# A change to a kernel

A Trainium2 kernel in raw Bass. Each change is traced through the code before it is run; then its result is given, and at the end why.

## The inputs

From the reference program:

~~~python
kernel_name = 'mk_macaron_d1_jaxref_r8_6e96cd'
~~~

The reference program's inputs, by name, type and shape:

~~~text
L0_attn_x: float32 [4, 1024, 256]
L0_attn_WQ: float32 [2048, 256]
L0_attn_bQ: float32 [2048]
L0_attn_WK: float32 [512, 256]
L0_attn_bK: float32 [512]
L0_attn_WV: float32 [512, 256]
L0_attn_bV: float32 [512]
L0_attn_proj: float32 [2048, 256]
L0_ffn_w_gate_router: float32 [8, 256]
L0_ffn_w_gate_proj: float32 [8, 96, 256]
L0_ffn_w_up_proj: float32 [8, 96, 256]
L0_ffn_w_down_proj: float32 [8, 256, 96]
~~~

## The kernel

This version passes the check below. Parts that the changes do not touch are left out, as marked.

~~~python
from contextlib import ExitStack
import numpy as np
import concourse.bass as bass
from concourse import mybir
F32 = mybir.dt.float32
F32R = mybir.dt.float32r
BF16 = mybir.dt.bfloat16
U32 = mybir.dt.uint32
ALU = mybir.AluOpType
ACT = mybir.ActivationFunctionType
AX = mybir.AxisListType
P = 128
B, T, D = 4, 1024, 256
KD = D // P
TILES = B * T // P
E, FE = 8, 96
F = E * FE
FB = F // P
CT = 4
CN = CT * P
CHUNKS = TILES // CT
HS, NH, NG = 128, 16, 4
R = NH // NG
QT = T // P
EPS = 1e-5
MASKED = -3.0e38
def need(eng, sem, value):
    if isinstance(value, int) and value <= 0:
        return
    eng.wait_ge(sem, value)
class Chain:
    def __init__(self, nc, eng, sem, base, spare):
        self.nc, self.eng, self.sem, self.base, self.spare, self.n = nc, eng, sem, base, spare, 0
# ... lines 34 to 43 left out
def as_f32(ap):
    return ap.bitcast(F32)
def prep_buffers(sb):
    return {
        "stats": sb("stats", [P, CT, 6]), "mv": sb("mv", [P, CT, 2]), "veps": sb("veps", [P, CT]),
        "rstd": sb("rstd", [P, CT]), "xn": sb("xn", [P, CT, D]),
        "xt_hi": sb("xt_hi", [P, 2, KD, CN], F32R), "xt_lo": sb("xt_lo", [P, 2, KD, CN], F32R),
# ... lines 51 to 53 left out
        "prob": sb("prob", [P, CT, 2]), "one1": sb("one1", [P, CT, E]), "one2": sb("one2", [P, CT, E]),
        "wtok": sb("wtok", [P, CT, E]), "wsp": sb("wsp", [P, CT, 2, E], F32R),
        "wt": sb("wt", [2 * E, 2, CN], F32R),
# ... lines 57 to 63 stand in the diff
        self.xt_made, self.xt_hi_done, self.xt_lo_done = sem("xt_made"), sem("xt_hi_done"), sem("xt_lo_done")
        self.lg_made, self.lg_t_done, self.lg_tok_made = sem("lg_made"), sem("lg_t_done"), sem("lg_tok_made")
        self.gap_done, self.th_done, self.wsp_done = sem("gap_done"), sem("th_done"), sem("wsp_done")
        self.wt_made, self.wt_done = sem("wt_made"), sem("wt_done")
        self.vstep, self.pstep = sem("vstep"), sem("pstep")
    def rstd_of(self, pool, c):
        nc, buf = self.nc, self.buf
        pool.wait_ge(self.stats_done, c + 1)
        nc.gpsimd.tensor_tensor(buf["veps"][:, :], buf["mv"][:, :, 1], self.consts["eps"][:, :],
                                ALU.add).then_inc(self.pstep, 1)
        pool.wait_ge(self.pstep, c + 1)
        nc.gpsimd.tensor_tensor(buf["rstd"][:, :], buf["veps"][:, :], self.consts["mhalf"][:, :],
                                ALU.pow).then_inc(self.rstd_done, 1)
    def xt_high(self, act, c, par, k, bank):
        act.wait_ge(self.xt_made, KD * c + k + 1)
        self.nc.scalar.activation(self.buf["xt_hi"][:, par, k, :], bank, ACT.Copy).then_inc(self.xt_hi_done, 1)
    def logits_out(self, act, c, bank):
        act.wait_ge(self.lg_made, c + 1)
        self.nc.scalar.activation(self.buf["lg_t"][:, :], bank[0:2 * E, :], ACT.Copy).then_inc(self.lg_t_done, 1)
# ... lines 83 to 88 left out
    def statistics(self, dve, c):
        nc, buf = self.nc, self.buf
        if self.x_in is not None:
            dve.wait_ge(self.x_in, 16 * (c + 1))
        chain = Chain(nc, dve, self.vstep, self.VSTEPS * c, buf["spare"][:, :])
        for k in range(CT):
            chain.link(nc.vector.bn_stats(buf["stats"][:, k, :], self.x[:, c * CT + k, :]))
        chain.settle_first()
        for k in range(CT):
            last = nc.vector.bn_aggr(buf["mv"][:, k, :], buf["stats"][:, k, :])
        last.then_inc(self.stats_done, 1)
    def normalise(self, dve, c):
        buf = self.buf
        dve.wait_ge(self.rstd_done, c + 1)
        need(dve, self.xt_made, KD * c)
        for k in range(CT):
            last = self.nc.vector.tensor_scalar(buf["xn"][:, k, :], self.x[:, c * CT + k, :], buf["mv"][:, k, 0:1],
                                                buf["rstd"][:, k:k + 1], ALU.subtract, ALU.mult)
        last.then_inc(self.xn_done, 1)
    def xt_low(self, dve, c, par, k, bank):
        dve.wait_ge(self.xt_hi_done, KD * c + k + 1)
        self.nc.vector.tensor_tensor(self.buf["xt_lo"][:, par, k, :], bank, as_f32(self.buf["xt_hi"][:, par, k, :]),
                                     ALU.subtract).then_inc(self.xt_lo_done, 1)
    def top_two(self, dve, c, bank):
        nc, buf = self.nc, self.buf
# ... lines 114 to 134 left out
    def token_weights(self, dve, c):
        nc, buf = self.nc, self.buf
# ... lines 137 to 153 left out
    def transposes(self, pe, c, k, bank):
        pe.wait_ge(self.xn_done, c + 1)
        if k > 0:
            pe.wait_ge(self.xt_lo_done, KD * c + k)
        for t in range(CT):
            last = self.nc.tensor.transpose(bank[:, t * P:(t + 1) * P], self.buf["xn"][:, t, k * P:(k + 1) * P],
                                            self.consts["ident"][:, :])
        last.then_inc(self.xt_made, 1)
    def logits(self, pe, c, par, bank):
        pe.wait_ge(self.xt_lo_done, KD * (c + 1))
        terms = [(k, self.buf[xt]) for xt in ("xt_hi", "xt_lo") for k in range(KD)]
        for i, (k, xt) in enumerate(terms):
            last = self.nc.tensor.matmul(bank[0:2 * E, :], self.w["rt"][:, k, :], xt[:, par, k, :],
                                         start=i == 0, stop=i == len(terms) - 1)
        last.then_inc(self.lg_made, 1)
    def logits_by_token(self, pe, c, bank):
        pe.wait_ge(self.lg_t_done, c + 1)
        for t in range(CT):
            last = self.nc.tensor.matmul(bank[:, t * E:(t + 1) * E], self.buf["lg_t"][:, t * P:(t + 1) * P],
                                         self.consts["pair"][:, :], start=True, stop=True)
        last.then_inc(self.lg_tok_made, 1)
    def weights_by_feature(self, pe, c, bank):
        pe.wait_ge(self.wsp_done, c + 1)
        for t in range(CT):
            last = self.nc.tensor.transpose(bank[0:2 * E, t * P:(t + 1) * P],
# ... lines 179 to 185 stand in the diff
            return ctx.enter_context(nc.sbuf_tensor(f"{name}_{n}", shape, dt))
        def sem(n):
            return ctx.enter_context(nc.semaphore(f"{name}_{n}"))
        xt_hi, xt_lo, wt = prep.buf["xt_hi"], prep.buf["xt_lo"], prep.buf["wt"]
        sg = sb("sg", [P, 2, CN])
# ... lines 191 to 196 left out
        wb_ps, dn_ps, misc_ps = banks["q"][0][:, :], [banks["q"][1], banks["q"][2]], banks["q"][3][:, :]
        gate_made, up_made, wb_made = sem("gate_made"), sem("up_made"), sem("wb_made")
        silu_done, gu_done, hid_done = sem("silu_done"), sem("gu_done"), sem("hid_done")
        hi_done, lo_done = sem("hi_done"), sem("lo_done")
        dn_made, dn_free = sem("dn_made"), sem("dn_free")
        block = ctx.enter_context(nc.Block())
        if load is not None:
# ... lines 204 to 207 left out
            x_in = prep.x_in
# ... lines 209 to 213 left out
        if load is not None or store is not None:
            @block.sync
            def _(sp):
                if load is not None:
                    sp.dma_start(ident[:, :], load["ident"]).then_inc(id_in, 16)
                    for c in range(CHUNKS):
                        sp.dma_start(x[:, c * CT:(c + 1) * CT, :], load["x"][:, c * CT:(c + 1) * CT, :]).then_inc(x_in, 16)
                        sp.wait_ge(x_in, 16 * (c + 1))
                    for n in ("ident_b", "mask_b"):
                        sp.dma_start(consts[n][:, :], load[n]).then_inc(att_in, 16)
                    for n in ("wq", "wk", "wv", "proj", "bq", "bk", "bv"):
                        sp.dma_start(load["attn"][n][0], load["attn"][n][1]).then_inc(att_in, 16)
                    sp.wait_ge(wsplit, GU_READY)
                    for i, n in enumerate(("wq", "proj")):
                        if i:
                            sp.wait_ge(folded, R - 1)
# ... lines 230 to 240 stand in the diff
                pool.wait_ge(small_in, 16 * 6)
                prep.rstd_of(pool, 0)
            with pool.Fori(1, CHUNKS) as c:
                prep.rstd_of(pool, c)
            if load is not None:
                pool.wait_ge(att_in, 16 * 9)
                for i, total in enumerate((load["attn"]["wq"][0], load["attn"]["proj"][0])):
                    flat = total.rearrange("p g d -> p (g d)")
                    pool.wait_ge(rep_in[i], 16 * (R - 1))
                    for r in range(R - 1):
                        nc.gpsimd.tensor_tensor(flat, flat, repeats[r], ALU.add).then_inc(folded, 1)
                        pool.wait_ge(folded, i * (R - 1) + r + 1)
                bq = load["attn"]["bq"][0]
# ... lines 254 to 259 stand in the diff
                for k in range(KD):
                    act.dma_start(raw_gu[:, k, 0:F], load["w_gate"][:, k, :]).then_inc(gu_in, 16)
                    act.dma_start(raw_gu[:, k, F:2 * F], load["w_up"][:, k, :]).then_inc(gu_in, 16)
                act.dma_start(raw_rt[:, :, :], load["w_router"]).then_inc(small_in, 16)
                act.dma_start(raw_sel[:, :, :], load["sel"]).then_inc(small_in, 16)
                act.dma_start(pair[:, :], load["pair"]).then_inc(small_in, 16)
                act.dma_start(iota[:, :], load["iota"]).then_inc(small_in, 16)
                act.dma_start(consts["eps"][:, :], load["eps"]).then_inc(small_in, 16)
                act.dma_start(consts["mhalf"][:, :], load["mhalf"]).then_inc(small_in, 16)
                act.dma_start(raw_dn[:, :, :], load["w_down"]).then_inc(dn_in, 16)
            def silu(c, fb):
# ... lines 271 to 273 left out
                nc.scalar.activation(sg[:, fb % 2, :], gate_ps[fb % 2], ACT.Silu).then_inc(silu_done, 1)
            def hi(c, par, fb):
                act.wait_ge(hid_done, c * FB + fb + 1)
# ... lines 277 to 313 left out
        def _(dve):
# ... lines 315 to 329 left out
            def low(c, par, fb):
                n = c * FB + fb
                dve.wait_ge(hi_done, n + 1)
                nc.vector.tensor_tensor(h_lo[:, par, fb, :], hid[:, fb % 2, :], as_f32(h_hi[:, par, fb, :]),
                                        ALU.subtract).then_inc(lo_done, 1)
            def residual(c, k):
                dve.wait_ge(dn_made, CT * c + k + 1)
                nc.vector.tensor_tensor(x[:, c * CT + k, :], dn_ps[k % 2][:, 0:D], x[:, c * CT + k, :],
                                        ALU.add).then_inc(dn_free, 1)
            def chunk(c, par, first, last):
# ... lines 340 to 345 left out
                if not last:
                    prep.normalise(dve, c + 1)
                gate_up(c, 1)
                low(c, par, 0)
# ... lines 350 to 356 stand in the diff
                gate_up(c, 2)
                weigh(c, 2)
                gate_up(c, 3)
# ... lines 360 to 371 left out
            nc.vector.memset(prep.buf["spare"][:, :], 0.0).then_inc(dn_free, 2)
            if load is not None:
                prep.statistics(dve, 0)
                prep.normalise(dve, 0)
                dve.wait_ge(gu_in, 16 * 2 * KD)
# ... lines 377 to 387 left out
            with dve.Fori(0, (CHUNKS - 2) // 2) as j:
                chunk(2 * j + 1, 1, False, False)
                chunk(2 * j + 2, 0, False, False)
# ... lines 391 to 397 stand in the diff
        def _(pe):
            def product(out, block_of, par):
                terms = [(k, a, b) for a, b in split_terms("gu_hi", "gu_lo", xt_hi, xt_lo) for k in range(KD)]
                for i, (k, a, b) in enumerate(terms):
# ... lines 402 to 404 left out
            def gate(c, par, fb):
                need(pe, silu_done, c * FB + fb - 1)
                product(gate_ps[fb % 2], slice(fb * P, (fb + 1) * P), par).then_inc(gate_made, 1)
            def up(c, par, fb):
                need(pe, gu_done, c * FB + fb - 1)
                product(up_ps[fb % 2], slice(F + fb * P, F + (fb + 1) * P), par).then_inc(up_made, 1)
# ... lines 411 to 415 left out
            def down(c, par, t):
                if t == 0:
                    pe.wait_ge(lo_done, FB * (c + 1))
                    if load is not None and isinstance(c, int) and c == 0:
                        pe.wait_ge(wsplit, DN_READY)
                pe.wait_ge(dn_free, CT * c + t + 1)
# ... lines 422 to 428 left out
                up(c, par, fb)
                weight(c, par, fb)
            def chunk(c, par, first, last):
# ... lines 432 to 438 stand in the diff
                hidden(c, par, 2)
                if not last:
                    prep.logits(pe, c + 1, 1 - par, misc_ps)
# ... lines 442 to 448 left out
            if load is not None:
# ... lines 450 to 455 left out
                prep.logits_by_token(pe, 0, misc_ps)
                prep.weights_by_feature(pe, 0, misc_ps)
            chunk(0, 0, True, False)
            with pe.Fori(0, (CHUNKS - 2) // 2) as j:
                chunk(2 * j + 1, 1, False, False)
# ... lines 461 to 472 stand in the diff
    VW = D + 2
    def __init__(self, nc, aw, banks, sb, sem):
        self.nc, self.aw, self.banks = nc, aw, banks
        VW = self.VW
        self.a_hi, self.a_lo = sb("a_hi", [P, KD, D], F32R), sb("a_lo", [P, KD, D], F32R)
        self.b_hi, self.b_lo = sb("b_hi", [P, KD, VW], F32R), sb("b_lo", [P, KD, VW], F32R)
# ... lines 479 to 549 stand in the diff
        def sem(n):
            return ctx.enter_context(nc.semaphore(f"att_{n}"))
# ... lines 552 to 558 stand in the diff
        shift = sb("shift", [P, 2])
        neg_max, bias = sb("neg_max", [P, 2]), sb("bias", [P, 2])
# ... lines 561 to 602 stand in the diff
                act.wait_ge(bias_done, g + 1)
                need(act, inv_done, g - 1)
                nc.scalar.activation(prob[:, g % 2, 0:n], s_ps[g % 2][:, 0:n], ACT.Exp, bias=bias[:, g % 2:g % 2 + 1],
                                     accum_out=total[:, g % 2:g % 2 + 1]).then_inc(exp_done, 1)
            def pt_high(g, r):
                k = min(CT, g % QT + 1 - r * CT)
                G = group0(g) + r
# ... lines 610 to 668 stand in the diff
                                        ALU.subtract).then_inc(v_done, 1)
            def maximum(g):
                i = g % QT
                dve.wait_ge(s_made, g + 1)
                nc.vector.tensor_reduce(neg_max[:, g % 2:g % 2 + 1], s_ps[g % 2][:, 0:(i + 1) * P], AX.X, ALU.max,
                                        negate=True).then_inc(max_done, 1)
            def exp_bias(g):
                dve.wait_ge(max_done, g + 1)
                dve.wait_ge(shift_done, g + 1)
                c = shift[:, g % 2:g % 2 + 1]
                nc.vector.tensor_scalar(bias[:, g % 2:g % 2 + 1], neg_max[:, g % 2:g % 2 + 1], c, c,
                                        ALU.subtract, ALU.add).then_inc(bias_done, 1)
            def pt_low(g, r):
                k = min(CT, g % QT + 1 - r * CT)
                G = group0(g) + r
                dve.wait_ge(pt_hi_done, G + 1)
                blocks = slice(r * CT, r * CT + k)
                nc.vector.tensor_tensor(pt_lo[:, blocks, :].rearrange("p k c -> p (k c)"), pt_ps[G % 2][:, 0:k * P],
                                        as_f32(pt_hi[:, blocks, :]).rearrange("p k c -> p (k c)"),
                                        ALU.subtract).then_inc(pt_lo_done, 1)
            def inverse(g):
                dve.wait_ge(exp_done, g + 1)
                nc.vector.reciprocal(inv[:, g % 2:g % 2 + 1], total[:, g % 2:g % 2 + 1]).then_inc(inv_done, 1)
# ... lines 692 to 741 stand in the diff
            def group(out, pairs):
                for n, (a, b) in enumerate(pairs):
# ... lines 744 to 778 stand in the diff
                                         skip_group_check=True)
                last = nc.tensor.matmul(s_ps[g % 2][:, n - P:n], consts["ident_b"][:, :], consts["mask_b"][:, :],
                                        start=False, stop=True, skip_group_check=True)
                last.then_inc(s_made, 1)
            def prob_transposes(g):
                i = g % QT
                pe.wait_ge(exp_done, g + 1)
                for r in range(groups[i]):
                    G = group0(g) + r
                    need(pe, pt_lo_done, G - 1)
                    for k in range(r * CT, min(i + 1, (r + 1) * CT)):
                        last = nc.tensor.transpose(pt_ps[G % 2][:, (k - r * CT) * P:(k - r * CT + 1) * P],
                                                   prob[:, g % 2, k * P:(k + 1) * P], ident[:, :])
                    last.then_inc(pt_made, 1)
            def values(g):
                i = g % QT
# ... lines 795 to 829 stand in the diff
        def sb(n, shape, dt=F32):
            return ctx.enter_context(nc.sbuf_tensor(n, shape, dt))
        x = sb("x", [P, TILES, D])
        consts = {
            "ident": sb("ident", [P, P]),
# ... lines 835 to 837 left out
            "mhalf": sb("mhalf", [P, CT]),
            "eps": sb("eps", [P, CT]),
# ... lines 840 to 847 left out
            "wq": sb("wq", [P, NG, D]), "wk": sb("wk", [P, NG, D]), "wv": sb("wv", [P, NG, D]),
            "proj": sb("proj", [P, NG, D]),
            "bq": sb("bq", [P, R, NG]), "bk": sb("bk", [P, NG]), "bv": sb("bv", [P, NG]),
# ... lines 851 to 859 left out
        load = {
# ... lines 861 to 869 left out
        banks = {
            "s": [ctx.enter_context(nc.psum_tensor(f"s{i}", [P, T], F32)) for i in range(2)],
            "q": [ctx.enter_context(nc.psum_tensor(f"q{i}", [P, CN], F32)) for i in range(4)],
        }
        def sem(n):
# ... lines 875 to 886 stand in the diff
    bf16 = mybir.dt.np(BF16)
    g = {k: np.asarray(v) for k, v in inputs.items()}
# ... lines 889 to 918 left out
~~~

## The check

Each version is built for the chip and then run in the instruction-level simulator with its race detector on. The run must end, and the outputs must be finite and agree with the reference within bounds. A version can fail by a data race, a semaphore race, a deadlock, NaN or inf, wrong values, a read of memory that it has not written, or a refusal by the build. The simulator fills memory that was never written with NaN and refuses most reads of bytes that still belong to an earlier tile. The race detector takes semaphore waits and drains, with what follows from them, as order. Queue order serves between TensorE's matmuls and transposes, except in the row-tile case below; on another engine it does not order a compute instruction's write after an earlier compute instruction's read, whatever the distance. It also counts as data races, when nothing orders them, two engines on one PSUM bank and 32-partition quadrant, reads included; two matmuls from different row tiles of one tiling mode into one bank and quadrant; and two Pool instructions in which different Q7 cores both read or both write the same 16 partitions, the cores being counted from each operand's start partition. A wait on an engine's compute instruction covers its earlier compute instructions. Most reads of SBUF or PSUM bytes last written under another tensor's name are refused, padding included.

## Change 1, to the kernel above

~~~diff
--- before.py
+++ after.py
@@ -57,7 +57,7 @@
     }
 class Prep:
     VSTEPS = 16
-    def __init__(self, nc, name, x, consts, w, buf, sem, x_in=None):
+    def __init__(self, nc, x, consts, w, buf, sem, x_in=None):
         self.nc, self.x, self.consts, self.w, self.x_in = nc, x, consts, w, x_in
         self.buf = buf
         self.stats_done, self.rstd_done, self.xn_done = sem("stats_done"), sem("rstd_done"), sem("xn_done")
@@ -179,7 +179,8 @@
                                             as_f32(self.buf["wsp"][:, t, :, :]).rearrange("p a e -> p (a e)"),
                                             self.consts["ident"][:, :])
         last.then_inc(self.wt_made, 1)
-def moe_phase(nc, name, x, consts, w, banks, prep, load=None, store=None, fold=None):
+def moe_phase(nc, name, x, consts, w, banks, prep, load=None, store=None, fold=None, after=None):
+    put_off = fold is None
     ident, sel, pair, iota = consts["ident"], consts["sel"], consts["pair"], consts["iota"]
     with ExitStack() as ctx:
         def sb(n, shape, dt=F32):
@@ -230,11 +231,11 @@
                         for r in range(1, R):
                             sp.dma_start(repeats[r - 1], load["attn"][n + "_repeats"][r]).then_inc(rep_in[i], 16)
                 if store is not None:
-                    for c in range(CHUNKS):
-                        sp.wait_ge(dn_free, CT * (c + 1) + 2)
-                        sp.dma_start(store["out"][:, c * CT:(c + 1) * CT, :],
-                                     x[:, c * CT:(c + 1) * CT, :]).then_inc(store["sem"], 16)
-                    sp.wait_ge(store["sem"], 16 * CHUNKS)
+                    stores = [(c * CT, CT) for c in range(CHUNKS - 1)] + [(t, 1) for t in range(TILES - CT, TILES)]
+                    for t, n in stores:
+                        sp.wait_ge(dn_free, t + n + 2)
+                        sp.dma_start(store["out"][:, t:t + n, :], x[:, t:t + n, :]).then_inc(store["sem"], 16)
+                    sp.wait_ge(store["sem"], 16 * len(stores))
         @block.gpsimd
         def _(pool):
             if load is not None:
@@ -254,6 +255,7 @@
                 for r in range(1, R):
                     nc.gpsimd.tensor_tensor(bq[:, 0, :], bq[:, 0, :], bq[:, r, :], ALU.add).then_inc(folded, 1)
                     pool.wait_ge(folded, 2 * (R - 1) + r)
+                after.rstd_of(pool, 0)
         @block.scalar
         def _(act):
             if load is not None:
@@ -350,7 +352,7 @@
                 weigh(c, 1)
                 low(c, par, 1)
                 for k in range(CT):
-                    if not first:
+                    if not first and not (put_off and last and k >= CT - KD):
                         residual(c - 1, k)
                     if not last and k < KD:
                         prep.xt_low(dve, c + 1, 1 - par, k, misc_ps)
@@ -391,7 +393,12 @@
             chunk(CHUNKS - 1, 1, False, True)
             low(CHUNKS - 1, 1, FB - 1)
             if fold is not None:
+                after.statistics(dve, 0)
                 fold.dve(dve)
+                after.normalise(dve, 0)
+            else:
+                for k in range(CT - KD, CT):
+                    residual(CHUNKS - 2, k)
             for k in range(CT):
                 residual(CHUNKS - 1, k)
         @block.tensor
@@ -432,7 +439,7 @@
                 hidden(c, par, 0)
                 hidden(c, par, 1)
                 for t in range(CT):
-                    if not first:
+                    if not first and not (put_off and last and t >= CT - KD):
                         down(c - 1, 1 - par, t)
                     if not last and t < KD:
                         prep.transposes(pe, c + 1, t, misc_ps)
@@ -461,12 +468,12 @@
                 chunk(2 * j + 2, 0, False, False)
             chunk(CHUNKS - 1, 1, False, True)
             if fold is not None:
-                pe.wait_ge(silu_done, CHUNKS * FB)
-                pe.wait_ge(gu_done, CHUNKS * FB)
-                pe.wait_ge(hid_done, CHUNKS * FB)
                 pe.wait_ge(att_in, 16 * 9)
                 pe.wait_ge(folded, 3 * (R - 1))
-                fold.pe(pe)
+                fold.pe(pe, ((silu_done, CHUNKS * FB), (gu_done, CHUNKS * FB)))
+            if put_off:
+                for t in range(CT - KD, CT):
+                    down(CHUNKS - 2, 0, t)
             for t in range(CT):
                 down(CHUNKS - 1, 1, t)
 class Fold:
@@ -479,71 +486,67 @@
         self.b_f = sb("b_f", [P, KD, VW])
         self.y_bias, self.v_bias = sb("y_bias", [P, KD]), sb("v_bias", [P, D + 1])
         self.made, self.high, self.pad = sem("fold_made"), sem("fold_high"), sem("fold_pad")
-    def pe(self, pe):
+    def pe(self, pe, used):
         def group(out, pairs):
             for n, (a, b) in enumerate(pairs):
                 last = self.nc.tensor.matmul(out, a, b, start=n == 0, stop=n == len(pairs) - 1)
             return last
         wq, wk, wv, proj, bq, bk, bv = (self.aw[n] for n in ("wq", "wk", "wv", "proj", "bq", "bk", "bv"))
         gs = range(NG)
-        (s0, s1), (q0, _, _, q3) = self.banks["s"], self.banks["q"]
+        s0, s1, q3 = self.banks["s"][0], self.banks["s"][1], self.banks["q"][3]
         blocks = [slice(m * P, (m + 1) * P) for m in range(KD)]
         for m, d in enumerate(blocks):
-            last = group(s0[:, m * CN:m * CN + D], [(wq[:, g, d], wk[:, g, :]) for g in gs])
+            last = group(q3[:, m * D:(m + 1) * D], [(wq[:, g, d], wk[:, g, :]) for g in gs])
+        last.then_inc(self.made, 1)
+        for gates_and_ups_read in used:
+            pe.wait_ge(*gates_and_ups_read)
+        for m, d in enumerate(blocks):
+            group(s0[:, m * CN:m * CN + D], [(wv[:, g, d], proj[:, g, :]) for g in gs])
+            last = group(s0[:, m * CN + D:m * CN + D + 1], [(wq[:, g, d], bk[:, g:g + 1]) for g in gs])
         last.then_inc(self.made, 1)
         for m, d in enumerate(blocks):
-            group(s1[:, m * CN:m * CN + D], [(wv[:, g, d], proj[:, g, :]) for g in gs])
-            last = group(s1[:, m * CN + D:m * CN + D + 1], [(wq[:, g, d], bk[:, g:g + 1]) for g in gs])
-        last.then_inc(self.made, 1)
-        for m, d in enumerate(blocks):
-            group(q3[:, m:m + 1], [(wk[:, g, d], bq[:, 0, g:g + 1]) for g in gs])
-        group(q0[:, 0:D], [(bv[:, g:g + 1].broadcast_to([P, P]), proj[:, g, :]) for g in gs])
-        group(q0[:, D:D + 1], [(bq[:, 0, g:g + 1].broadcast_to([P, P]), bk[:, g:g + 1]) for g in gs]).then_inc(self.made, 1)
+            group(s1[:, D + 1 + m:D + 2 + m], [(wk[:, g, d], bq[:, 0, g:g + 1]) for g in gs])
+        group(s1[:, 0:D], [(bv[:, g:g + 1].broadcast_to([P, P]), proj[:, g, :]) for g in gs])
+        group(s1[:, D:D + 1], [(bq[:, 0, g:g + 1].broadcast_to([P, P]), bk[:, g:g + 1]) for g in gs]).then_inc(self.made, 1)
     def act(self, act):
-        s0, s1 = (s[:, :].rearrange("p (m n) -> p m n", m=KD) for s in self.banks["s"])
+        q3 = self.banks["q"][3][:, :].rearrange("p (m n) -> p m n", m=KD)
+        s0 = self.banks["s"][0][:, :].rearrange("p (m n) -> p m n", m=KD)
         copy = self.nc.scalar.activation
         act.wait_ge(self.made, 1)
-        copy(self.a_hi[:, :, :], s0[:, :, 0:D], ACT.Copy).then_inc(self.high, 1)
+        copy(self.a_hi[:, :, :], q3, ACT.Copy).then_inc(self.high, 1)
         act.wait_ge(self.made, 2)
-        copy(self.b_f[:, :, 0:D], s1[:, :, 0:D], ACT.Copy, scale=HS ** -0.5).then_inc(self.high, 1)
-        copy(self.b_f[:, :, D:D + 1], s1[:, :, D:D + 1], ACT.Copy).then_inc(self.high, 1)
+        copy(self.b_f[:, :, 0:D], s0[:, :, 0:D], ACT.Copy, scale=HS ** -0.5).then_inc(self.high, 1)
+        copy(self.b_f[:, :, D:D + 1], s0[:, :, D:D + 1], ACT.Copy).then_inc(self.high, 1)
         act.wait_ge(self.high, 3)
         act.wait_ge(self.pad, 1)
         copy(self.b_hi[:, :, :], self.b_f[:, :, :], ACT.Copy).then_inc(self.high, 1)
     def dve(self, dve):
-        s0 = self.banks["s"][0][:, :].rearrange("p (m n) -> p m n", m=KD)
-        q0, _, _, q3 = self.banks["q"]
+        q3 = self.banks["q"][3][:, :].rearrange("p (m n) -> p m n", m=KD)
+        s1 = self.banks["s"][1]
         vector = self.nc.vector
         vector.memset(self.b_f[:, :, D + 1:], 0.0).then_inc(self.pad, 1)
         dve.wait_ge(self.high, 1)
-        vector.tensor_tensor(self.a_lo[:, :, :], s0[:, :, 0:D], as_f32(self.a_hi[:, :, :]), ALU.subtract)
+        vector.tensor_tensor(self.a_lo[:, :, :], q3, as_f32(self.a_hi[:, :, :]), ALU.subtract)
         dve.wait_ge(self.made, 3)
-        vector.tensor_copy(self.y_bias[:, :], q3[:, 0:KD])
-        vector.tensor_scalar(self.v_bias[:, 0:D], q0[:, 0:D], HS ** -0.5, None, ALU.mult)
-        vector.tensor_copy(self.v_bias[:, D:D + 1], q0[:, D:D + 1])
+        vector.tensor_copy(self.y_bias[:, :], s1[:, D + 1:D + 1 + KD])
+        vector.tensor_scalar(self.v_bias[:, 0:D], s1[:, 0:D], HS ** -0.5, None, ALU.mult)
+        vector.tensor_copy(self.v_bias[:, D:D + 1], s1[:, D:D + 1])
         dve.wait_ge(self.high, 4)
         vector.tensor_tensor(self.b_lo[:, :, :], self.b_f[:, :, :], as_f32(self.b_hi[:, :, :]), ALU.subtract)
-def attention_phase(nc, x, consts, fold, banks, prep):
+def attention_phase(nc, x, consts, fold, banks, first, prep):
     ident = consts["ident"]
     STEPS = B * QT
-    AHEAD = 3
+    AHEAD = CT
     VW = fold.VW
-    VR = QT + 1
+    RING = (QT + AHEAD) // CT
+    VR = QT + 2
     a_hi, a_lo, b_hi, b_lo, y_bias, v_bias = fold.a_hi, fold.a_lo, fold.b_hi, fold.b_lo, fold.y_bias, fold.v_bias
     groups = [(i + CT) // CT for i in range(QT)]
     GROUPS = sum(groups)
     def group0(g):
         return g // QT * GROUPS + sum(groups[:g % QT])
-    order = [("t", t) for t in range(AHEAD)] + [("y", 0), ("v", 0)]
-    at_step = []
-    for g in range(STEPS):
-        units = {"t": ("t", g + AHEAD) if g + AHEAD < STEPS else None, "v": ("v", g + 1) if g + 1 < STEPS else None,
-                 "y": ("y", (g + 1) // 2) if g % 2 and g + 1 < STEPS else None}
-        at_step.append(units)
-        order += [u for u in units.values() if u]
-    at_step.append({"t": None, "v": None, "y": None})
-    unit = {u: n for n, u in enumerate(order)}
-    high = {u: n for n, u in enumerate(u for u in order if u[0] != "v")}
+    def place(t):
+        return t // CT % RING, slice(t % CT * P, (t % CT + 1) * P)
     with ExitStack() as ctx:
         def sb(n, shape, dt=F32):
             return ctx.enter_context(nc.sbuf_tensor(f"att_{n}", shape, dt))
@@ -552,7 +555,7 @@
         stats, mv = sb("stats", [P, 2, 6]), sb("mv", [P, 2, 2])
         veps, rstd = sb("veps", [P, 2]), sb("rstd", [P, 2])
         xn = sb("xn", [P, 2, D])
-        xt_hi, xt_lo = sb("xt_hi", [P, 2, KD, T], F32R), sb("xt_lo", [P, 2, KD, T], F32R)
+        xt_hi, xt_lo = sb("xt_hi", [P, RING, KD, CN], F32R), sb("xt_lo", [P, RING, KD, CN], F32R)
         yt_hi, yt_lo = sb("yt_hi", [P, 2, KD, 2 * P], F32R), sb("yt_lo", [P, 2, KD, 2 * P], F32R)
         v_f = sb("v_f", [P, 2, D])
         v_hi, v_lo = sb("v_hi", [P, VR, D], F32R), sb("v_lo", [P, VR, D], F32R)
@@ -561,42 +564,46 @@
         prob = sb("prob", [P, 2, T])
         total, inv = sb("total", [P, 2]), sb("inv", [P, 2])
         pt_hi, pt_lo = sb("pt_hi", [P, QT, P], F32R), sb("pt_lo", [P, QT, P], F32R)
-        s_ps, pt_ps, pv_ps, misc_ps = banks["s"], banks["q"][0:2], banks["q"][2], banks["q"][3]
-        prep_bank = s_ps[0][:, 0:CN]
+        first.buf = {**first.buf, "xt_hi": xt_hi, "xt_lo": xt_lo}
+        s_ps, pt_ps = banks["s"], banks["q"][0:2]
+        pv_ps, t_ps = banks["q"][2][:, 0:D], banks["q"][2][:, D:2 * D]
+        vy_ps = banks["q"][3]
+        prep_bank = vy_ps[:, :]
         stats_made, stats_done, rstd_done, xn_done = (sem(n) for n in ("stats_made", "stats_done", "rstd_done", "xn_done"))
         pstep = sem("pstep")
-        misc_made, misc_hi, misc_free = sem("misc_made"), sem("misc_hi"), sem("misc_free")
-        shift_done, v_hi_done, v_done = sem("shift_done"), sem("v_hi_done"), sem("v_done")
+        t_made, xt_hi_done, xt_lo_done = sem("t_made"), sem("xt_hi_done"), sem("xt_lo_done")
+        y_made, y_hi_done, y_lo_done = sem("y_made"), sem("y_hi_done"), sem("y_lo_done")
+        v_made, shift_done, v_f_done, v_hi_done, v_done = (sem(n) for n in ("v_made", "shift_done", "v_f_done", "v_hi_done", "v_done"))
         s_made, max_done, bias_done, exp_done = sem("s_made"), sem("max_done"), sem("bias_done"), sem("exp_done")
         pt_made, pt_hi_done, pt_lo_done = sem("pt_made"), sem("pt_hi_done"), sem("pt_lo_done")
         inv_done, pv_made, x_done = sem("inv_done"), sem("pv_made"), sem("x_done")
         block = ctx.enter_context(nc.Block())
         @block.gpsimd
         def _(pool):
-            for t in range(STEPS):
-                pool.wait_ge(stats_done, t + 1)
-                need(pool, xn_done, t - 1)
-                nc.gpsimd.tensor_tensor(veps[:, t % 2:t % 2 + 1], mv[:, t % 2, 1:2], consts["eps"][:, 0:1],
+            for n in range(STEPS - CT):
+                pool.wait_ge(stats_done, n + 1)
+                need(pool, xn_done, n - 1)
+                nc.gpsimd.tensor_tensor(veps[:, n % 2:n % 2 + 1], mv[:, n % 2, 1:2], consts["eps"][:, 0:1],
                                         ALU.add).then_inc(pstep, 1)
-                pool.wait_ge(pstep, t + 1)
-                nc.gpsimd.tensor_tensor(rstd[:, t % 2:t % 2 + 1], veps[:, t % 2:t % 2 + 1], consts["mhalf"][:, 0:1],
+                pool.wait_ge(pstep, n + 1)
+                nc.gpsimd.tensor_tensor(rstd[:, n % 2:n % 2 + 1], veps[:, n % 2:n % 2 + 1], consts["mhalf"][:, 0:1],
                                         ALU.pow).then_inc(rstd_done, 1)
             prep.rstd_of(pool, 0)
         @block.scalar
         def _(act):
             def xt_high(t):
-                b, i = divmod(t, QT)
-                act.wait_ge(misc_made, unit[("t", t)] + 1)
-                nc.scalar.activation(xt_hi[:, b % 2, :, i * P:(i + 1) * P],
-                                     misc_ps[:, 0:D].rearrange("p (k c) -> p k c", k=KD), ACT.Copy).then_inc(misc_hi, 1)
+                four, cols = place(t)
+                act.wait_ge(t_made, t - CT + 1)
+                nc.scalar.activation(xt_hi[:, four, :, cols], t_ps.rearrange("p (k c) -> p k c", k=KD),
+                                     ACT.Copy).then_inc(xt_hi_done, 1)
             def y_high(p):
-                act.wait_ge(misc_made, unit[("y", p)] + 1)
+                act.wait_ge(y_made, p + 1)
                 for m in range(KD):
-                    last = nc.scalar.activation(yt_hi[:, p % 2, m, :], misc_ps[:, m * 2 * P:(m + 1) * 2 * P], ACT.Identity,
+                    last = nc.scalar.activation(yt_hi[:, p % 2, m, :], vy_ps[:, m * 2 * P:(m + 1) * 2 * P], ACT.Identity,
                                                 bias=y_bias[:, m:m + 1])
-                last.then_inc(misc_hi, 1)
+                last.then_inc(y_hi_done, 1)
             def v_high(t):
-                act.wait_ge(misc_free, unit[("v", t)] + 1)
+                act.wait_ge(v_f_done, t + 1)
                 nc.scalar.activation(v_hi[:, t % VR, :], v_f[:, t % 2, :], ACT.Copy).then_inc(v_hi_done, 1)
             def exps(g):
                 n = (g % QT + 1) * P
@@ -610,59 +617,61 @@
                 act.wait_ge(pt_made, G + 1)
                 nc.scalar.activation(pt_hi[:, r * CT:r * CT + k, :].rearrange("p k c -> p (k c)"),
                                      pt_ps[G % 2][:, 0:k * P], ACT.Copy).then_inc(pt_hi_done, 1)
-            for u in order[:AHEAD + 2]:
-                {"t": xt_high, "y": y_high, "v": v_high}[u[0]](*u[1:])
+            first.xt_high(act, 0, 0, 0, pt_ps[0][:, :])
+            first.xt_high(act, 0, 0, 1, pt_ps[1][:, :])
+            y_high(0)
+            v_high(0)
             for g in range(STEPS + 1):
-                units = at_step[g]
+                if g + AHEAD < STEPS:
+                    xt_high(g + AHEAD)
                 if g > 0:
-                    for r in range(groups[(g - 1) % QT]):
-                        pt_high(g - 1, r)
-                if units["t"]:
-                    xt_high(*units["t"][1:])
+                    pt_high(g - 1, 0)
+                if g + 1 < STEPS:
+                    v_high(g + 1)
+                if g > 0 and groups[(g - 1) % QT] > 1:
+                    pt_high(g - 1, 1)
+                if g == STEPS - 1:
+                    prep.logits_out(act, 0, prep_bank)
+                if g % 2 and g + 1 < STEPS:
+                    y_high((g + 1) // 2)
                 if g < STEPS:
                     exps(g)
-                if g == STEPS - 1:
+                if g == STEPS - 2:
                     prep.xt_high(act, 0, 0, 0, prep_bank)
-                if units["v"]:
-                    v_high(*units["v"][1:])
-                if g == STEPS - 1:
                     prep.xt_high(act, 0, 0, 1, prep_bank)
-                if units["y"]:
-                    y_high(*units["y"][1:])
-            prep.logits_out(act, 0, prep_bank)
             prep.tanh(act, 0)
             prep.weights_out(act, 0, 0, prep_bank)
         @block.vector
         def _(dve):
             def statistics(t):
-                need(dve, rstd_done, t - 1)
-                nc.vector.bn_stats(stats[:, t % 2, :], x[:, t, :]).then_inc(stats_made, 1)
-                dve.wait_ge(stats_made, t + 1)
-                nc.vector.bn_aggr(mv[:, t % 2, :], stats[:, t % 2, :]).then_inc(stats_done, 1)
+                n = t - CT
+                need(dve, rstd_done, n - 1)
+                nc.vector.bn_stats(stats[:, n % 2, :], x[:, t, :]).then_inc(stats_made, 1)
+                dve.wait_ge(stats_made, n + 1)
+                nc.vector.bn_aggr(mv[:, n % 2, :], stats[:, n % 2, :]).then_inc(stats_done, 1)
             def normalise(t):
-                dve.wait_ge(rstd_done, t + 1)
-                if t >= 2:
-                    dve.wait_ge(misc_made, unit[("t", t - 2)] + 1)
-                nc.vector.tensor_scalar(xn[:, t % 2, :], x[:, t, :], mv[:, t % 2, 0:1], rstd[:, t % 2:t % 2 + 1],
+                n = t - CT
+                dve.wait_ge(rstd_done, n + 1)
+                need(dve, t_made, n - 1)
+                nc.vector.tensor_scalar(xn[:, n % 2, :], x[:, t, :], mv[:, n % 2, 0:1], rstd[:, n % 2:n % 2 + 1],
                                         ALU.subtract, ALU.mult).then_inc(xn_done, 1)
             def xt_low(t):
-                b, i = divmod(t, QT)
-                cols = slice(i * P, (i + 1) * P)
-                dve.wait_ge(misc_hi, high[("t", t)] + 1)
-                nc.vector.tensor_tensor(xt_lo[:, b % 2, :, cols], misc_ps[:, 0:D].rearrange("p (k c) -> p k c", k=KD),
-                                        as_f32(xt_hi[:, b % 2, :, cols]), ALU.subtract).then_inc(misc_free, 1)
+                four, cols = place(t)
+                dve.wait_ge(xt_hi_done, t - CT + 1)
+                nc.vector.tensor_tensor(xt_lo[:, four, :, cols], t_ps.rearrange("p (k c) -> p k c", k=KD),
+                                        as_f32(xt_hi[:, four, :, cols]), ALU.subtract).then_inc(xt_lo_done, 1)
             def y_low(p):
-                dve.wait_ge(misc_hi, high[("y", p)] + 1)
+                dve.wait_ge(y_hi_done, p + 1)
                 for m in range(KD):
-                    last = nc.vector.scalar_tensor_tensor(yt_lo[:, p % 2, m, :], misc_ps[:, m * 2 * P:(m + 1) * 2 * P],
+                    last = nc.vector.scalar_tensor_tensor(yt_lo[:, p % 2, m, :], vy_ps[:, m * 2 * P:(m + 1) * 2 * P],
                                                           y_bias[:, m:m + 1], as_f32(yt_hi[:, p % 2, m, :]),
                                                           ALU.add, ALU.subtract)
-                last.then_inc(misc_free, 1)
+                last.then_inc(y_lo_done, 1)
             def v_value(t):
-                dve.wait_ge(misc_made, unit[("v", t)] + 1)
-                nc.vector.tensor_tensor(shift[:, t % 2:t % 2 + 1], misc_ps[:, D:D + 1], v_bias[:, D:D + 1],
+                dve.wait_ge(v_made, t + 1)
+                nc.vector.tensor_tensor(shift[:, t % 2:t % 2 + 1], vy_ps[:, D:D + 1], v_bias[:, D:D + 1],
                                         ALU.add).then_inc(shift_done, 1)
-                nc.vector.tensor_tensor(v_f[:, t % 2, :], misc_ps[:, 0:D], v_bias[:, 0:D], ALU.add).then_inc(misc_free, 1)
+                nc.vector.tensor_tensor(v_f[:, t % 2, :], vy_ps[:, 0:D], v_bias[:, 0:D], ALU.add).then_inc(v_f_done, 1)
             def v_low(t):
                 dve.wait_ge(v_hi_done, t + 1)
                 nc.vector.tensor_tensor(v_lo[:, t % VR, :], v_f[:, t % 2, :], as_f32(v_hi[:, t % VR, :]),
@@ -692,50 +701,50 @@
             def residual(g):
                 dve.wait_ge(pv_made, g + 1)
                 dve.wait_ge(inv_done, g + 1)
-                nc.vector.scalar_tensor_tensor(x[:, g, :], pv_ps[:, 0:D], inv[:, g % 2:g % 2 + 1], x[:, g, :],
+                nc.vector.scalar_tensor_tensor(x[:, g, :], pv_ps, inv[:, g % 2:g % 2 + 1], x[:, g, :],
                                                ALU.mult, ALU.add).then_inc(x_done, 1)
-            statistics(0)
-            for t in range(AHEAD):
-                statistics(t + 1)
-                normalise(t)
-                xt_low(t)
-            normalise(AHEAD)
+            statistics(CT)
+            first.xt_low(dve, 0, 0, 0, pt_ps[0][:, :])
+            first.xt_low(dve, 0, 0, 1, pt_ps[1][:, :])
+            normalise(CT)
             y_low(0)
             v_value(0)
             v_low(0)
             for g in range(STEPS + 1):
-                units = at_step[g]
                 ahead = g + AHEAD + 1
-                if g > 0:
-                    for r in range(groups[(g - 1) % QT]):
-                        pt_low(g - 1, r)
                 if ahead < STEPS:
                     statistics(ahead)
-                if g == STEPS - 2:
+                if g == STEPS - CT:
                     prep.statistics(dve, 0)
-                if units["t"]:
-                    xt_low(*units["t"][1:])
+                if g + AHEAD < STEPS:
+                    xt_low(g + AHEAD)
+                if g + 1 < STEPS:
+                    v_value(g + 1)
+                if g > 0:
+                    pt_low(g - 1, 0)
+                    if groups[(g - 1) % QT] > 1:
+                        pt_low(g - 1, 1)
+                if g + 1 < STEPS:
+                    v_low(g + 1)
+                if ahead < STEPS:
+                    normalise(ahead)
                 if g < STEPS:
                     maximum(g)
                     exp_bias(g)
-                if g == STEPS - 2:
+                if g == STEPS - CT + 1:
                     prep.normalise(dve, 0)
                 if g > 0:
                     inverse(g - 1)
+                if g % 2 and g + 1 < STEPS:
+                    y_low((g + 1) // 2)
+                if g == STEPS - 2:
+                    prep.xt_low(dve, 0, 0, 0, prep_bank)
                 if g == STEPS - 1:
-                    prep.xt_low(dve, 0, 0, 0, prep_bank)
-                if ahead < STEPS:
-                    normalise(ahead)
+                    prep.top_two(dve, 0, prep_bank)
                 if g > 0:
                     residual(g - 1)
-                if units["v"]:
-                    v_value(*units["v"][1:])
-                    v_low(*units["v"][1:])
-                if g == STEPS - 1:
+                if g == STEPS - 2:
                     prep.xt_low(dve, 0, 0, 1, prep_bank)
-                if units["y"]:
-                    y_low(*units["y"][1:])
-            prep.top_two(dve, 0, prep_bank)
             prep.token_weights(dve, 0)
         @block.tensor
         def _(pe):
@@ -744,35 +753,40 @@
                     last = nc.tensor.matmul(out, a, b, start=n == 0, stop=n == len(pairs) - 1)
                 return last
             def transposes(t):
-                need(pe, misc_free, unit[("t", t)])
-                pe.wait_ge(xn_done, t + 1)
+                n = t - CT
+                need(pe, xt_lo_done, n)
+                pe.wait_ge(xn_done, n + 1)
                 for k in range(KD):
-                    last = nc.tensor.transpose(misc_ps[:, k * P:(k + 1) * P], xn[:, t % 2, k * P:(k + 1) * P], ident[:, :])
-                last.then_inc(misc_made, 1)
+                    last = nc.tensor.transpose(t_ps[:, k * P:(k + 1) * P], xn[:, n % 2, k * P:(k + 1) * P], ident[:, :])
+                last.then_inc(t_made, 1)
             def y(p):
-                b, j = divmod(p, QT // 2)
-                pe.wait_ge(misc_free, unit[("y", p)])
-                cols = slice(j * 2 * P, (j + 1) * 2 * P)
+                need(pe, v_f_done, 2 * p)
+                need(pe, xt_lo_done, 2 * p + 2 - CT)
+                four, _ = place(2 * p)
+                cols = slice(2 * p % CT * P, (2 * p % CT + 2) * P)
                 for m in range(KD):
-                    pairs = [(a[:, k, m * P:(m + 1) * P], t[:, b % 2, k, cols])
+                    pairs = [(a[:, k, m * P:(m + 1) * P], t[:, four, k, cols])
                              for a, t in split_terms(a_hi, a_lo, xt_hi, xt_lo) for k in range(KD)]
-                    last = group(misc_ps[:, m * 2 * P:(m + 1) * 2 * P], pairs)
-                last.then_inc(misc_made, 1)
+                    last = group(vy_ps[:, m * 2 * P:(m + 1) * 2 * P], pairs)
+                last.then_inc(y_made, 1)
             def v(t):
-                b, i = divmod(t, QT)
-                pe.wait_ge(misc_free, unit[("v", t)])
-                pairs = [(a[:, b % 2, k, i * P:(i + 1) * P], w[:, k, :])
+                four, cols = place(t)
+                pe.wait_ge(y_lo_done, t // 2 + 1)
+                need(pe, v_f_done, t)
+                need(pe, xt_lo_done, t + 1 - CT)
+                pairs = [(a[:, four, k, cols], w[:, k, :])
                          for a, w in split_terms(xt_hi, xt_lo, b_hi, b_lo) for k in range(KD)]
-                group(misc_ps[:, 0:VW], pairs).then_inc(misc_made, 1)
+                group(vy_ps[:, 0:VW], pairs).then_inc(v_made, 1)
             def scores(g):
-                b, i = divmod(g, QT)
+                i = g % QT
                 need(pe, exp_done, g - 1)
-                pe.wait_ge(misc_free, unit[("y", g // 2)] + 1)
+                pe.wait_ge(y_lo_done, g // 2 + 1)
                 n = (i + 1) * P
                 here = slice(i % 2 * P, (i % 2 + 1) * P)
                 for c0 in range(0, n, CN):
                     width = min(CN, max(n - c0, 2 * P))
-                    pairs = [(a[:, g // 2 % 2, k, here], t[:, b % 2, k, c0:c0 + width])
+                    four, _ = place(g - i + c0 // P)
+                    pairs = [(a[:, g // 2 % 2, k, here], t[:, four, k, 0:width])
                              for a, t in split_terms(yt_hi, yt_lo, xt_hi, xt_lo) for k in range(KD)]
                     for m, (q, keys) in enumerate(pairs):
                         nc.tensor.matmul(s_ps[g % 2][:, c0:c0 + width], q, keys, start=m == 0, stop=False,
@@ -795,35 +809,40 @@
                 need(pe, x_done, g)
                 pe.wait_ge(v_done, g + 1)
                 pe.wait_ge(pt_lo_done, group0(g) + groups[i])
-                first = g - i
-                pairs = [(p[:, k, :], w[:, (first + k) % VR, :])
+                start = g - i
+                pairs = [(p[:, k, :], w[:, (start + k) % VR, :])
                          for k in range(i + 1) for p, w in split_terms(pt_hi, pt_lo, v_hi, v_lo)]
-                group(pv_ps[:, 0:D], pairs).then_inc(pv_made, 1)
-            for t in range(AHEAD):
-                transposes(t)
+                group(pv_ps, pairs).then_inc(pv_made, 1)
+            for k in range(KD):
+                for t in range(CT):
+                    last = nc.tensor.transpose(pt_ps[k][:, t * P:(t + 1) * P], first.buf["xn"][:, t, k * P:(k + 1) * P],
+                                               ident[:, :])
+                last.then_inc(first.xt_made, 1)
+            pe.wait_ge(first.xt_lo_done, KD)
             y(0)
             v(0)
             for g in range(STEPS + 1):
-                units = at_step[g]
+                if g + AHEAD < STEPS:
+                    transposes(g + AHEAD)
+                if g + 1 < STEPS:
+                    v(g + 1)
                 if g > 0:
                     prob_transposes(g - 1)
-                if units["t"]:
-                    transposes(*units["t"][1:])
+                if g == STEPS - 1:
+                    prep.logits(pe, 0, 0, prep_bank)
                 if g < STEPS:
                     scores(g)
                 if g == STEPS - 1:
-                    pe.wait_ge(exp_done, g)
+                    prep.logits_by_token(pe, 0, prep_bank)
+                if g % 2 and g + 1 < STEPS:
+                    y((g + 1) // 2)
+                if g == STEPS - 2:
+                    pe.wait_ge(v_f_done, STEPS)
                     prep.transposes(pe, 0, 0, prep_bank)
                 if g > 0:
                     values(g - 1)
-                if g == STEPS - 1:
+                if g == STEPS - 2:
                     prep.transposes(pe, 0, 1, prep_bank)
-                if units["v"]:
-                    v(*units["v"][1:])
-                if units["y"]:
-                    y(*units["y"][1:])
-            prep.logits(pe, 0, 0, prep_bank)
-            prep.logits_by_token(pe, 0, prep_bank)
             prep.weights_by_feature(pe, 0, prep_bank)
 def build(nc, a, out):
     with ExitStack() as ctx:
@@ -875,12 +894,12 @@
             return ctx.enter_context(nc.semaphore(n))
         buf = prep_buffers(sb)
         fold = Fold(nc, aw, banks, sb, sem)
-        preps = [Prep(nc, n, x, consts, w, buf, lambda s, n=n: sem(f"{n}_{s}"), x_in)
-                 for n, x_in in (("prep1", sem("x_in")), ("prep2", None))]
-        moe_phase(nc, "moe1", x, consts, w, banks, preps[0], load=load, fold=fold)
-        attention_phase(nc, x, consts, fold, banks, preps[1])
+        moe1_prep, first, moe2_prep = (Prep(nc, x, consts, w, buf, lambda s, n=n: sem(f"{n}_{s}"), x_in)
+                                       for n, x_in in (("prep1", sem("x_in")), ("first", None), ("prep2", None)))
+        moe_phase(nc, "moe1", x, consts, w, banks, moe1_prep, load=load, fold=fold, after=first)
+        attention_phase(nc, x, consts, fold, banks, first, moe2_prep)
         out_t = out.rearrange("b (n p) d -> p (b n) d", p=P)
-        moe_phase(nc, "moe2", x, consts, w, banks, preps[1], store={"out": out_t, "sem": sem("stored")})
+        moe_phase(nc, "moe2", x, consts, w, banks, moe2_prep, store={"out": out_t, "sem": sem("stored")})
 def kernel(**inputs):
     import concourse.bacc as bacc
     from concourse.bass_utils import run_bass_kernel_spmd
~~~

### Trace

1. The diff, hunk by hunk.
   - `Prep.__init__` drops `name`. `moe_phase` gains `after` and `put_off`.
   - SP stores: seven 4-tile stores, then four 1-tile stores, paced by `dn_free`.
   - Pool adds `after.rstd_of`.
   - DVE and PE put off `residual`/`down` for tiles 2 and 3 of chunk 6 when `fold is None`. DVE adds `after.statistics` and `after.normalise`.
   - `Fold` moves its outputs from s0/s1/q3/q0 to q3/s0/s1. The `hid_done` wait goes.
   - Attention: AHEAD 4, RING 3, VR 10. `misc_*` is split into `t_*`, `xt_*`, `y_*` and `v_*` semaphores. `t_ps` shares q2 with `pv_ps`, and `vy_ps` is q3. The `first` prep handles tiles 0-3.
   - The order on PE, ACT and DVE is rewritten, with `prep` interleaved.
   - `build` makes three Preps.

2. Constants: CHUNKS=8, CT=4, KD=2, FB=6, QT=8, STEPS=32. `xt_hi`/`xt_lo` go from 16 KiB to 3*2*512*4 = 12 KiB each. `v_hi`/`v_lo` gain 1 KiB each. SBUF use in attention shrinks, so no sum is needed.

3. Does the put-off work in moe2 hold its counts? `dn_free` starts at 2. `down(6,0,2)` waits for 4*6+2+1=27, which is 2 plus 25 residuals, so residual(6,0) is done. PE runs down(6,2), down(6,3), down(7,0..3). DVE runs residual(6,2), (6,3), (7,0..3) after `low(CHUNKS - 1, 1, FB - 1)`. The orders match. Chunk 6 has par 0 and chunk 7 has par 1, so `h_hi` of chunk 6 survives. The last store of tile 31 waits for 34 = 2+32. The final store wait is 16*11, the full total. This part holds.

4. Does `after` in moe1 overwrite something still in use?
   - `statistics` writes `stats` and `mv`. The prep1 chunk 7 bn_aggr and normalise read them, and those reads reached DVE again through xn_done, xt_made and xt_hi_done in `xt_low`.
   - `normalise` writes `xn`, whose PE readers precede that same xt_hi_done.
   - Pool reaches `after.rstd_of` after its folding adds, which do not wait on DVE's new work, so `rstd_done` arrives.
   - The body of `Chain` is left out. A new `first_vstep` semaphore from base 0 matches VSTEPS*0.

5. Does Fold collide with gates or ups?
   - The first group fills q3 columns 0:512, formerly `misc_ps`. Its last reader is `weights_out`. The PE `weight` lines that would wait for it are left out.
   - s0 and s1 are written after silu_done and gu_done reach 48.
   - wb_ps (q0) is no longer written by Fold, so the dropped hid_done wait guards nothing there.
   - ACT reads q3, then DVE after `high` 1. DVE reads s1 after `made` 3, while ACT is on s0. These are different banks.
   - Groups sharing a bank run one after another, and each completes before the next start. The Trainium skill's PSUM page says that start clears bits and not data, so earlier sums stay.

6. Attention prologue. PE transposes `first.buf["xn"]` into pt_ps[0] and pt_ps[1], and increments first.xt_made to 2. ACT and DVE make xt_hi and xt_lo in ring slot 0. PE waits for first.xt_lo_done 2. `first.buf` is a new dictionary, so moe2's prep keeps the old xt buffers. No wait for first.xn_done orders `xn` across the blocks, but the block boundary does, as it does for the printed `a_lo` write in Fold and its PE read in `y`.

7. `y(0)`: `need(pe, v_f_done, 0)` and `need(pe, xt_lo_done, -2)` are skipped, and y_made becomes 1. ACT y_high(0) gives y_hi_done=1, and DVE y_low(0) gives y_lo_done=1. `v(0)`: `pe.wait_ge(y_lo_done, t // 2 + 1)` is 1, met. v_made=1, then v_value(0) gives v_f_done=1, followed by v_high(0) and v_low(0).

8. Trip g=0 on PE.
   - `transposes(4)`: n=0, needs xn_done 1, from `normalise(CT)`. Met.
   - `v(1)`: y_lo_done must be 1//2+1 = 1, met; v_f_done 1, met; xt_lo_done -2 is skipped.
   - `scores(0)`: y_lo_done 1, met. Width is 256 in slot 0.
   - g is even, so no `y`. ACT does xt_high(4), v_high(1), exps(0). DVE does statistics(5), xt_low(4), v_value(1), v_low(1), normalise(5), maximum(0), exp_bias(0). Every wait has its source.

9. Trip g=1 on PE. `transposes(5)`: n=1, xt_lo_done 1 and xn_done 2, both met. Next comes `v(g + 1)` = `v(2)`, whose first wait is `pe.wait_ge(y_lo_done, t // 2 + 1)`: 2//2+1 = 2. Who gives the second increment? `y_lo_done` rises only in `y_low`, once per p. `y_low(1)` waits `dve.wait_ge(y_hi_done, p + 1)` = 2. `y_high(1)` waits `act.wait_ge(y_made, p + 1)` = 2. `y_made` 2 comes only from PE's `y(1)`.

10. Where is `y(1)` on PE? The prologue calls only `y(0)`. In the loop, `if g % 2 and g + 1 < STEPS: y((g + 1) // 2)` gives y(1) at g=1, after `v(2)`, `prob_transposes(0)` and `scores(1)` on the same queue. PE therefore sits at v(2) waiting for something behind it in its own program order. These are Python loops unrolled in order, and raw semaphore waits do not reorder.

11. Could another reading of the count save it? y_low does two instructions for KD=2, but only `last.then_inc(y_lo_done, 1)` increments, so the value after y_low(0) is 1. The semaphore is new and has no other increment in the block. The mirror wait in `y(p)`, `need(pe, v_f_done, 2 * p)`, counts v(0)..v(2p-1), which would suit y(p) issued before v(2p). The printed loop issues v(2p) first. The two disagree with the order, and the cycle is closed.

12. The others at that point: DVE finishes v_value(1) and the rest of g=0, then at g=1 does statistics(6) and xt_low(5), and stops at v_value(2) for v_made 3. ACT stops at pt_high(0,0) for pt_made 1, as prob_transposes(0) lies behind v(2). Pool waits for later statistics. Nothing can release PE.

13. Remaining place: `t_ps` and `pv_ps` share bank q2. `transposes(g+4)` waits for xn_done g+1 and xt_lo_done g, both earlier on DVE than `residual(g - 2)` in its trip g-1. A PE write beside a DVE read of q2 looks unordered from g=2 on. That lies past the stop in trip 1, since values(0) is behind v(2) as well.

14. Weighing: the wait in v(2) fails on every schedule and in the second trip, before any q2 conflict can execute. Nothing printed before it shows a race. The forecast is a hang in the attention phase, with PE waiting for y_lo_done 2 ahead of its own y(1). The q2 bank sharing ranks second, as a data race that would be met later.

Verdict before the run: it deadlocks (chance of passing: 2 in 100).

### Result

The version deadlocked.

~~~text
DeadlockException: Deadlock detected!
simulate(): machine quiescent with 18 timeline(s) still parked — deadlock:
  core 0 I-2029: parked on SemWait { wait: SyncWait { sync_type: semaphore, id: 172, ant_name: Some("att_stats_done"), wait_mode: sem_ge_imm, wait_value: Some(4), wait_reg: None }, receive_overhead_ns: 8 }
  core 0 I-2177: parked on SemWait { wait: SyncWait { sync_type: semaphore, id: 191, ant_name: Some("att_pt_made"), wait_mode: sem_ge_imm, wait_value: Some(1), wait_reg: None }, receive_overhead_ns: 8 }
  core 0 I-2574: parked on SemWait { wait: SyncWait { sync_type: semaphore, id: 182, ant_name: Some("att_v_made"), wait_mode: sem_ge_imm, wait_value: Some(3), wait_reg: None }, receive_overhead_ns: 7 }
[cut]
~~~

## Trying a fix

Steps 9 and 10 found this: DVE parked on att_v_made 3, ACT on att_pt_made 1, Pool on att_stats_done 4; PE's line is cut. The counts in `v` and `y` must follow the issued order, and step 13's q2 overlap needs `x_done`. Reordering would touch three engines.

~~~diff
--- before.py
+++ after.py
@@ -756,4 +756,5 @@
                 n = t - CT
                 need(pe, xt_lo_done, n)
+                need(pe, x_done, n - 1)
                 pe.wait_ge(xn_done, n + 1)
                 for k in range(KD):
@@ -761,5 +762,5 @@
                 last.then_inc(t_made, 1)
             def y(p):
-                need(pe, v_f_done, 2 * p)
+                need(pe, v_f_done, 2 * p + 1 if p else 0)
                 need(pe, xt_lo_done, 2 * p + 2 - CT)
                 four, _ = place(2 * p)
@@ -772,5 +773,5 @@
             def v(t):
                 four, cols = place(t)
-                pe.wait_ge(y_lo_done, t // 2 + 1)
+                pe.wait_ge(y_lo_done, max(1, (t + 1) // 2))
                 need(pe, v_f_done, t)
                 need(pe, xt_lo_done, t + 1 - CT)
~~~

The issued order is y0 v0 v1 v2 y1 v3 v4 y2, so v(2) now needs one `y_lo_done`, v(3) two, and y(1) three `v_f_done`. Every awaited increment precedes on its engine. The `x_done` wait in trip g counts residual(g - 2) of trip g - 1, so no cycle arises, and bank q2 is ordered. The remaining risk is a race in the moe phases or the q3 tail, partly resting on left-out lines; passing is likelier than not. Chance of passing: 77 in 100.

The patched version passed the check.

The run bears out the new counts in `v` and `y`: the cycle is gone and the values agree. It does not show that the `x_done` wait or the larger `v_f_done` count was needed, since neither was tested alone, and it was not run on a chip. The patch cures the fault. It also orders `transposes(g + 4)` after `residual(g - 2)`, as the check's rule on one PSUM bank asks of their accesses to q2. Issuing `y` before `v` on TensorE, ScalarE and VectorE was another place.

## Why change 1 failed

The rule comes from the code: each engine runs its printed program in order, and a `wait_ge` stops everything behind it, so an awaited increment must not depend on a later instruction of the same queue.

Before the change, `order` listed the units as they were issued, and `unit` numbered each wait on `misc_free` from it. The change kept `v` before `y` within a trip, but wrote counts that suit `y` before `v`.

For q2, the check's bank rule decides. Earlier, `pv_ps` had that bank to itself.

A chip would hang too: the wait cannot be met on any schedule, and the Trainium skill's page on debugging hangs names an unsatisfiable set of semaphore waits as a usual cause.

The trace in hindsight. The forecast of a hang was right. Steps 9 and 10 decided it, and step 11 rightly closed the escape by counting one increment per `y_low`. Step 12 is borne out by the three printed waits.

Step 11 also saw that `need(pe, v_f_done, 2 * p)` suits another order, but left its consequence unsaid: with `v(2 * p)` issued first, `y(p)` for p above 0 could overwrite `vy_ps` before `v_value(2 * p)` reads it. The patched version asks for `2 * p + 1`.

Step 13's second fault, transposes into `t_ps` beside `residual` reading `pv_ps` in q2, was not reached in the failing run. The patched version orders the two by `x_done`, so its pass does not show what the check would have said without that wait.

Steps 4 and 5 rested partly on left-out lines, the body of `Chain` and the `weight` lines. The failing run ended in attention and reported nothing on moe2's put-off work in step 3; the patched version ran through it and passed.

To carry over. When a change reorders units on an in-order engine, or gives their waits other semaphores or counts, recompute for each wait which increment supplies its value, and check that the chain back to it does not pass through an instruction later on the waiting engine's own queue. Do this for the first odd and even trips, where index halving changes the count.
